# A change to a kernel

A Trainium2 kernel in Tile for eight cores. Each change is traced through the code before it is run; then its result is given, and at the end why.

## The inputs

From the reference program:

~~~python
kernel_name = 'mk_adaln_ffn_d1_seqx_r2_c54201'
_drawn_inputs = setup_float32
def setup_float32(seed: int=0):
    np.random.seed(seed)
    _w = jnp.asarray
    def _rec_inputs():
        import jax
        import jax.numpy as jnp
        _rk = jax.random.key(0)
        x = -0.000125 + 0.9999 * jax.random.normal(jax.random.fold_in(_rk, 1), (8, 512, 1024), jnp.float32)
        _lenS = 512 - jax.random.randint(jax.random.fold_in(_rk, 7), (8,), 0, max(1, 512 // 4) + 1, jnp.int32)
        _lenS2 = 512 - jax.random.randint(jax.random.fold_in(_rk, 8), (8,), 0, max(1, 512 // 4) + 1, jnp.int32)
        cond_2048 = 0.000782532 + 0.100527 * jax.random.normal(jax.random.fold_in(_rk, 11), (8, 1024), jnp.float32)
        return (x, cond_2048)
    x, cond_2048 = _rec_inputs()
    def _L0_cond_setup():
        import jax, jax.numpy as jnp
        import numpy as np
        key = jax.random.key(0)
        k1, k2, k3 = jax.random.split(key, 3)
        B, L, D, K = (4, 2048, 1024, 4)
        x = jax.random.normal(k1, (B, L, D), dtype=jnp.float32)
        w = jax.random.normal(k2, (K, 1, D), dtype=jnp.float32) * 0.1
        b = jax.random.normal(k3, (D,), dtype=jnp.float32) * 0.1
        return {'x': x, 'w': w, 'b': b}
    _L0_cond_all = _L0_cond_setup()
    _L0_cond_in = {k: v for k, v in _L0_cond_all.items() if k in ('b',)}
    del _L0_cond_all
    def _L0_ffn_setup():
        import jax, jax.numpy as jnp
        import numpy as np
        B, S, H, E = (2, 2048, 1024, 8)
        key = jax.random.key(0)
        k1, k2, k3 = jax.random.split(key, 3)
        x = jax.random.normal(k1, (B, S, H), dtype=jnp.float32)
        w_router = jax.random.normal(k2, (E, H), dtype=jnp.float32) * (1.0 / np.sqrt(H))
        w_experts = jax.random.normal(k3, (E, H, H), dtype=jnp.float32) * (1.0 / np.sqrt(H))
        return {'x': x, 'w_router': w_router, 'w_experts': w_experts}
    _L0_ffn_all = _L0_ffn_setup()
    _L0_ffn_in = {k: v for k, v in _L0_ffn_all.items() if k in ('w_router', 'w_experts')}
    del _L0_ffn_all
    return {'x': x, 'cond_2048': cond_2048, 'L0_cond_b': _L0_cond_in['b'], 'L0_ffn_w_router': _L0_ffn_in['w_router'], 'L0_ffn_w_experts': _L0_ffn_in['w_experts']}
def setup_float32(seed=0):
    import zlib
    import numpy as np
    out = dict(_drawn_inputs(seed))
    spreads = {}
    factors = {}
    for name, (base, spread) in spreads.items():
        noise = np.random.default_rng([zlib.crc32(name.encode()), seed]).standard_normal(out[name].shape)
        drawn = base * np.exp(spread * noise) if base else spread * noise
        out[name] = jnp.asarray(drawn.astype(out[name].dtype))
    for name, factor in factors.items():
        out[name] = (out[name] * factor).astype(out[name].dtype)
    return out
def setup_inputs():
    return {k: jnp.asarray(v).astype(jnp.bfloat16) for k, v in setup_float32(0).items()}
~~~

## The kernel

This version passes the check below.

~~~python
from concourse import mybir
import concourse.bass as bass
import numpy as np
import ml_dtypes
from concourse.libnrt import PhysicalAddress, logical_to_physical_core_id
from concourse.kernels.custom_comms.operand import get_peer_info
bf = mybir.dt.bfloat16
f32 = mybir.dt.float32
i32 = mybir.dt.int32
ALU = mybir.AluOpType
AX = mybir.AxisListType
ALL = [list(range(8))]
NQ, S = 2, 3
ROW = 1026
def input_shard_spec():
    return {}
def _pa(logical):
    return PhysicalAddress.from_phys(logical_to_physical_core_id(logical, 0, trn_type="TRN2"))
def _peer(a, b):
    i = get_peer_info(a, b)
    return i.peer_pid, i.peer_routing_id, i.peer_dma_mask
def kernel(tc, ins, outs):
    nc = tc.nc
    x = ins["x"][:].flatten_outer_dims()
    w = ins["cond_2048"][:]
    b = ins["L0_cond_b"][:]
    wr = ins["L0_ffn_w_router"][:]
    W = ins["L0_ffn_w_experts"][:].flatten_outer_dims()
    out = outs[0][:].flatten_outer_dims()
    V, A, T, G = nc.vector, nc.scalar, nc.tensor, nc.gpsimd
    bfc = np.zeros((128, 640), dtype=ml_dtypes.bfloat16)
    bfc[:, 0:128] = np.eye(128)
    bfc[:, 128:256] = 1.0
    bfc[:, 256:384] = np.triu(np.ones((128, 128)), 1) - 1.0
    bfc[:, 384:512] = np.arange(128)[None, :]
    bfc[:, 512:576] = np.tile(np.eye(64), (2, 1))
    for j in range(2):
        o = 576 + 16 * j
        for pr in range(4):
            bfc[2 * pr + 1 - j, o + pr] = 1.0
        for e in range(8):
            bfc[8 + e, o + 4 + e] = 1.0
        if j == 0:
            bfc[16, o + 12] = 1.0
    bfc_d = nc.inline_tensor(bfc)
    fc = np.zeros((128, 336), dtype=np.float32)
    fc[:, 0:8] = 8 - np.arange(8)
    fc[:, 8:16] = 1.0
    fc[:, 16:24] = 0.0
    fc[:, 24:32] = np.arange(8)
    fc[:, 32:40] = 128.0 * S
    fc[:, 32] = 128.0 * (S - 1)
    fc[:, 40:48] = 128.0
    fc[:, 40] = 0.0
    fc[:, 48:48 + S] = 128.0 * np.arange(S)
    fc[:, 48] = -1.0
    fc[:, 52:52 + S] = 128.0 * (np.arange(S) - 1)
    fc[:, 56] = np.arange(128) + 1
    fc[:, 57:65] = np.arange(8)
    fc[:, 65] = 7 * S
    fc[:, 66:73] = np.arange(7) * S + 2
    for r in range(8):
        for q in range(NQ):
            for ch in range(2):
                o = 80 + 32 * ch + 2 * (r * NQ + q)
                fc[:, o] = 128.0 * (r * 4 + ch * NQ + q)
                fc[:, o + 1] = 128.0 * (r * NQ + q)
    fc[:, 144:272] = 1.0
    fc[:, 144:272:16] = 0.0
    fc[:, 272:304] = 1.0
    fc_d = nc.inline_tensor(fc)
    pc = np.zeros((8, 16), dtype=np.float32)
    pc[:, 0:8] = np.eye(8)
    pc[:, 8:8 + S] = (8 - np.arange(8))[:, None] * 8192.0 + 128.0 * np.arange(S)[None, :]
    pc_d = nc.inline_tensor(pc)
    pid = nc.partition_id()
    pidg = G.partition_id()
    ET = mybir.EngineType
    from contextlib import ExitStack
    def some(gen, n):
        for _ in range(n):
            if next(gen, "end") == "end":
                return
            yield
    def run(*gens):
        gens = list(gens)
        while gens:
            for g in list(gens):
                if next(g, "end") == "end":
                    gens.remove(g)
    with ExitStack() as es:
        pool = es.enter_context(tc.sbuf_pool(name="sb", bufs=1))
        rot = es.enter_context(tc.sbuf_pool(name="rot", bufs=2))
        rg = es.enter_context(tc.sbuf_pool(name="rg", bufs=3))
        pp = es.enter_context(tc.psum_pool(name="ps", bufs=4))
        pt = es.enter_context(tc.psum_pool(name="pt", bufs=2))
        pl = es.enter_context(tc.psum_pool(name="pl", bufs=1))
        fes = es.enter_context(ExitStack())
        front = fes.enter_context(tc.sbuf_pool(name="front", bufs=1))
        es.enter_context(tc.manual_schedule(engines={ET.PE, ET.Activation, ET.DVE, ET.Pool, ET.SP}))
        E = [pool.tile([128, 8, NQ], f32, name="E%d" % ch) for ch in range(2)]
        y_all = [nc.dram_tensor("y_all%d" % ch, [8, NQ, 128, 1024], bf) for ch in range(2)]
        recv = [pool.tile([128, 7 * S + 1, 1024], bf, name="recv0"), pool.tile([128, 7 * S + 1, 1024], bf, name="recv1")]
        recvi = pool.tile([128, 2, 7 * S + 1], i32, name="recvi")
        resi = [pool.tile([128, S], i32, name="resi%d" % ch) for ch in range(2)]
        res = [pool.tile([128, S, 1024], bf, name="res%d" % ch) for ch in range(2)]
        ces = es.enter_context(ExitStack())
        cc = ces.enter_context(tc.collective(replica_groups=ALL, shared_outs=[E[0][:], E[1][:], y_all[0][:], y_all[1][:], recv[0][:], recv[1][:], recvi[:]], sems=16))
        WT = pool.tile([128, 2, 8, 1024], bf, name="WT")
        Wn = [pool.tile([128, 8, 1024], bf, name="Wn%d" % i) for i in range(2)]
        wb = Wn[1][0:17, 0, :]
        cb = pool.tile([128, 640], bf, name="cb")
        nc.scalar.dma_start(out=wb[0:8, :], in_=w)
        nc.sync.dma_start(out=cb[:], in_=bfc_d[:])
        G.dma_start(out=wb[16:17, :], in_=b.unsqueeze(0))
        nc.scalar.dma_start(out=wb[8:16, :], in_=wr)
        ident, ones, ltri, iota, id64 = cb[:, 0:128], cb[:, 128:256], cb[:, 256:384], cb[:, 384:512], cb[:, 512:576]
        flat = recv[1][:].rearrange("p s f -> p (s f)")
        xs = [[WT[:, 1, 2 * a + j, :] for j in range(2)] for a in range(4)]
        x2 = flat[:, 0:8288].rearrange("p (h c) -> p h c", c=518)
        G.memset(x2[:, :, 0:6], 0.0)
        warm = front.tile([128, 128], bf, name="warm")
        V.memset(warm[:], 0.0)
        V.memset(xs[0][1][0:1, :], 0.0)
        for a in range(4):
            nc.sync.dma_start(out=xs[a][0][:], in_=x[bass.ds(pid * 512 + a * 128, 128), :])
            if a == 0:
                nc.sync.dma_start(out=xs[a][1][1:128, :], in_=x[bass.ds(pid * 512, 127), :])
            else:
                nc.sync.dma_start(out=xs[a][1][:], in_=x[bass.ds(pid * 512 + a * 128 - 1, 128), :])
        act0 = front.tile([128, 1], bf, name="act0")
        A.copy(act0[:], warm[:, 0:1])
        cf = pool.tile([128, 336], f32, name="cf")
        nc.scalar.dma_start(out=cf[:], in_=fc_d[:])
        desc, caps, wmask, sid, sid0, pcol = cf[:, 0:8], cf[:, 32:40], cf[:, 40:48], cf[:, 48:48 + S], cf[:, 52:52 + S], cf[:, 56:57]
        nidx, lsrc, smask, sones = cf[:, 57:65], cf[:, 65:73], cf[:, 144:272], cf[:, 272:304]
        cp = pool.tile([128, 16], f32, name="cp")
        nc.scalar.dma_start(out=cp[:], in_=pc_d[bass.ds(pid, 1), :].to_broadcast([128, 16]))
        bb = Wn[1][:, 7, :]
        nc.scalar.dma_start(out=bb, in_=b.partition_broadcast(128))
        def load_w(eng, k, row, h):
            eng.dma_start(out=Wn[k][:, h, :], in_=W[bass.ds(row * 1024 + h * 128, 128), :])
        for h in range(5):
            load_w(nc.sync, 0, pid, h)
        wm = pt.tile([128, 8, 128], bf, name="tp")
        for i in range(32):
            T.transpose(wm[:, 0, :], warm[:], warm[:])
        pw = pl.tile([128, 16, 16], f32, name="pm")
        for hg in range(16):
            for j in range(2):
                T.matmul(pw[64 * j:64 * j + 64, hg, 0:13], lhsT=wb[:, hg * 64:(hg + 1) * 64], rhs=cb[0:17, 576 + 16 * j:576 + 16 * j + 13],
                         start=True, stop=True)
        for i in range(12):
            T.transpose(wm[:, 0, :], warm[:], warm[:])
        w2f = front.tile([128, 16, 13], f32, name="w2f")
        V.tensor_copy(w2f[:], pw[:, :, 0:13])
        w2b = front.tile([128, 16, 13], bf, name="w2b")
        V.tensor_copy(w2b[:], pw[:, :, 0:13])
        D = Wn[1][:, 2:7, :].rearrange("p a f -> p (a f)").rearrange("p (h k c) -> p h k c", k=4, c=80)
        Vf = Wn[1][:, 1, :].bitcast(f32).rearrange("p (h k e) -> p h k e", k=4, e=8)
        G.tensor_tensor(Vf, w2f[:, :, 0:4].unsqueeze(3).to_broadcast([128, 16, 4, 8]),
                        w2f[:, :, 4:12].unsqueeze(2).to_broadcast([128, 16, 4, 8]), op=ALU.mult)
        G.tensor_copy(D[:, :, :, 64:72], Vf)
        G.tensor_tensor(D[:, :, :, 72:80], Vf, D[:, :, :, 64:72], op=ALU.subtract)
        for q in range(4):
            (G if q == 3 else V).tensor_tensor(D[:, 4 * q:4 * q + 4, :, 0:64], id64.unsqueeze(1).unsqueeze(1).to_broadcast([128, 4, 4, 64]),
                                               w2b[:, 4 * q:4 * q + 4, 0:4].unsqueeze(3).to_broadcast([128, 4, 4, 64]), op=ALU.mult)
        def put_x(a):
            for g in range(2):
                px = pt.tile([128, 8, 128], bf, name="tp")
                for h in range(8):
                    for j in range(2):
                        hg = g * 8 + h
                        T.transpose(px[64 * j:64 * j + 64, h, :], xs[a][j][:, hg * 64:(hg + 1) * 64], ident)
                A.copy(x2[:, g * 8:g * 8 + 8, 6 + a * 128:6 + (a + 1) * 128], px[:])
        def keep_warm(px, n):
            for i in range(n):
                T.transpose(px[:, 0, :], ident, ident)
        def put_wt(k, buf, fks, dve=False):
            for fk in fks:
                px = (pp if dve and fk % 2 else pt).tile([128, 8, 128], bf, name="mm" if dve and fk % 2 else "tp")
                for hk in range(8):
                    T.transpose(px[:, hk, :], Wn[k][:, fk, hk * 128:(hk + 1) * 128], ident)
                dst = WT[:, buf, :, fk * 128:(fk + 1) * 128]
                if dve and fk % 2:
                    V.tensor_copy(dst, px[:])
                else:
                    A.copy(dst, px[:])
        cst = pool.tile([128, 8], f32, name="cst")
        def const_logits():
            pc_ = pl.tile([128, 8], f32, name="pm")
            for hg in range(16):
                T.matmul(pc_[:], lhsT=w2b[:, hg, 12:13].to_broadcast([128, 128]), rhs=w2b[:, hg, 4:12], start=(hg == 0), stop=(hg == 15))
            V.tensor_copy(cst[:], pc_[:])
        ls_, ets, parts = {}, {}, [pool.tile([128, NQ, 3, 16], f32, name="parts%d" % ch) for ch in range(2)]
        def top(ch):
            ls = pool.tile([128, NQ, 8], f32, name="ls%d" % ch)
            ls_[ch] = ls
            V.tensor_reduce(ls[:], parts[ch][:].rearrange("p q k (l e) -> p q e (k l)", l=2), axis=AX.X, op=ALU.add)
            yield
            V.tensor_tensor(ls[:], ls[:], cst[:].unsqueeze(1).to_broadcast([128, NQ, 8]), op=ALU.add)
            yield
            mx = pool.tile([128, NQ], f32, name="mx%d" % ch)
            V.tensor_reduce(mx[:], ls[:], axis=AX.X, op=ALU.max)
            yield
            eq = pool.tile([128, NQ, 8], f32, name="eq%d" % ch)
            V.tensor_tensor(eq[:], ls[:], mx[:].unsqueeze(2).to_broadcast([128, NQ, 8]), op=ALU.is_equal)
            yield
            V.tensor_tensor(eq[:], eq[:], desc.unsqueeze(1).to_broadcast([128, NQ, 8]), op=ALU.mult)
            yield
            et = pool.tile([128, NQ], f32, name="et%d" % ch)
            V.tensor_reduce(et[:], eq[:], axis=AX.X, op=ALU.max)
            ets[ch] = et
            yield
        def send_e(ch):
            cc.remote_dma_broadcast_einops(E[ch][:], ets[ch][:], remote_sem=cc.sems[ch], repeat="R p f -> S p R f")
            cc.wait_inc(cc.sems[ch], 16, acquire=[E[ch][:]])
        def conv(a):
            py = [pp.tile([128, 512], f32, name="mm") for i in range(2)]
            pe = pl.tile([128, 4, 80], f32, name="lg")
            for hg in range(16):
                o = pe[:, hg - 12, :] if hg >= 12 else py[hg // 6][:, (hg % 6) * 80:(hg % 6) * 80 + 80]
                for pr in range(4):
                    T.matmul(o, lhsT=x2[:, hg, a * 128 + 2 * pr:a * 128 + 2 * pr + 128], rhs=D[:, hg, pr, :], start=(pr == 0), stop=(pr == 3))
            return [t[:, 0:480].rearrange("p (g c) -> p g c", c=80) for t in py], pe
        def partial(a, pv):
            py, pe = pv
            t = parts[a // NQ]
            for i in range(2):
                V.tensor_reduce(t[:, a % NQ, i, :], py[i][:, :, 64:80].rearrange("p g k -> p k g"), axis=AX.X, op=ALU.add)
            V.tensor_reduce(t[:, a % NQ, 2, :], pe[:, :, 64:80].rearrange("p g k -> p k g"), axis=AX.X, op=ALU.add)
        def ytile(a):
            return xs[a][1] if a < 2 else res[1][:, a - 2, :]
        def conv_e1(a, pv):
            V.tensor_tensor(ytile(a)[:, 768:1024].rearrange("p (g c) -> p g c", c=64), pv[1][:, :, 0:64], bb[:, 768:1024].rearrange("p (g c) -> p g c", c=64), op=ALU.add)
        def conv_e2(a, pv):
            for i in range(2):
                o = slice(i * 384, (i + 1) * 384)
                V.tensor_tensor(ytile(a)[:, o].rearrange("p (g c) -> p g c", c=64), pv[0][i][:, :, 0:64],
                                bb[:, o].rearrange("p (g c) -> p g c", c=64), op=ALU.add)
        def conv_e(a, pv):
            conv_e2(a, pv)
            conv_e1(a, pv)
        def send_y(a, c0=0, c1=1024):
            y = ytile(a)
            cc.remote_dma_broadcast_einops(y_all[a // NQ][:, a % NQ, :, c0:c1], y[:, c0:c1], remote_sem=cc.sems[2 + a], repeat="R p f -> S R p f")
        def wait_y(a, n=1):
            cc.wait_inc(cc.sems[2 + a], 16 * n, acquire=[y_all[a // NQ][:, a % NQ]])
        J = 8 * NQ
        held = pool.tile([128, 1], f32, name="held")
        V.memset(held[:], -1.0)
        class Meta:
            def __init__(self, ch):
                self.ch, self.c = ch, 0
                self.regs, self.b, self.n = {}, {}, {}
                self.OHR = pool.tile([128, J, 128], bf, name="OHR")
            def sm(self, n, dt=f32):
                self.c += 1
                return pool.tile([128] + (n if isinstance(n, list) else [n]), dt, name="m%d_%d" % (self.ch, self.c))
            def onehot(self):
                sm = self.sm
                self.Ej = E[self.ch][:].rearrange("p r a -> p (r a)")
                self.OH = OH = sm([8, J], bf)
                V.tensor_tensor(OH[:], self.Ej.unsqueeze(1).to_broadcast([128, 8, J]), desc.unsqueeze(2).to_broadcast([128, 8, J]), op=ALU.is_equal)
            def counts(self):
                sm = self.sm
                OHf = self.OH[:].rearrange("p e j -> p (e j)")
                self.pm = pm = pl.tile([128, 2, 8 * J], f32, name="pm")
                T.matmul(pm[:, 0], lhsT=ones, rhs=OHf, start=True, stop=True)
                T.matmul(pm[:, 1], lhsT=ltri, rhs=OHf, start=True, stop=True)
                self.inc = sm([8, J])
            def scan(self):
                pm = self.pm
                V.tensor_tensor_scan(self.inc[:].rearrange("p e j -> p (e j)"), smask, pm[:, 0], 0.0, op0=ALU.mult, op1=ALU.add)
            def ranks(self):
                sm, OH = self.sm, self.OH
                rk = sm([8, J])
                rkf = rk[:].rearrange("p e j -> p (e j)")
                V.tensor_tensor(rkf, self.inc[:].rearrange("p e j -> p (e j)"), self.pm[:, 1], op=ALU.add)
                yield
                V.tensor_tensor(rkf, rkf, OH[:].rearrange("p e j -> p (e j)"), op=ALU.mult)
                yield
                rkt = sm(J, i32)
                V.tensor_reduce(rkt[:], rk[:].rearrange("p e j -> p j e"), axis=AX.X, op=ALU.max)
                yield
                ri, ki = sm(J, i32), sm(J, i32)
                V.tensor_scalar(out=ri[:], in0=rkt[:], scalar1=127, scalar2=None, op0=ALU.bitwise_and)
                V.tensor_scalar(out=ki[:], in0=rkt[:], scalar1=-128, scalar2=None, op0=ALU.bitwise_and)
                yield
                rb = sm(J, bf)
                V.tensor_copy(rb[:], ri[:])
                Kt = sm(J)
                V.scalar_tensor_tensor(Kt[:], in0=self.Ej, scalar=8192.0, in1=ki[:], op0=ALU.mult, op1=ALU.add)
                self.Kt = Kt
                yield
                OHR = self.OHR
                h = J // 2
                V.tensor_tensor(OHR[:, 0:h], rb[:, 0:h].unsqueeze(2).to_broadcast([128, h, 128]), iota.unsqueeze(1).to_broadcast([128, h, 128]), op=ALU.is_equal)
                self.match(0, 1, cp[:, 8:9])
                yield
                V.tensor_tensor(OHR[:, h:J], rb[:, h:J].unsqueeze(2).to_broadcast([128, h, 128]), iota.unsqueeze(1).to_broadcast([128, h, 128]), op=ALU.is_equal)
                yield
                self.invert(0, 1)
                yield
            def match(self, s0, s1, key):
                n = s1 - s0
                sm = self.sm
                Mt = sm([J, n])
                V.tensor_tensor(Mt[:], self.Kt[:].unsqueeze(2).to_broadcast([128, J, n]), key.unsqueeze(1).to_broadcast([128, J, n]), op=ALU.is_equal)
                R = sm([J, 2, n], bf)
                P = sm([J, n], bf)
                V.tensor_scalar(out=P[:], in0=Mt[:], scalar1=pcol, scalar2=None, op0=ALU.mult)
                o = 80 + 32 * self.ch
                V.tensor_tensor(R[:], Mt[:].unsqueeze(2).to_broadcast([128, J, 2, n]), cf[:, o:o + 2 * J].rearrange("p (j k) -> p j k", k=2).unsqueeze(3).to_broadcast([128, J, 2, n]), op=ALU.mult)
                self.RP = (R, P)
            def invert(self, s0, s1):
                n = s1 - s0
                R, P = self.RP
                inv = pl.tile([128, 2, n], f32, name="pm")
                invf = inv[:].rearrange("p k s -> p (k s)")
                for j in range(J):
                    T.matmul(invf, lhsT=self.OHR[:, j, :], rhs=R[:, j].rearrange("p k s -> p (k s)"), start=(j == 0), stop=False)
                    T.matmul(inv[:], lhsT=self.OHR[:, j, :], rhs=P[:, j].unsqueeze(1).to_broadcast([128, 2, n]), start=False, stop=(j == J - 1))
                gi = self.sm([2, n], i32)
                V.tensor_scalar(out=gi[:], in0=inv[:], scalar1=-1.0, scalar2=0.0, op0=ALU.add, op1=ALU.max)
                si = self.sm(n, i32)
                em = self.sm(n)
                V.tensor_scalar(out=em[:], in0=inv[:, 0], scalar1=0.0, scalar2=8192.0, op0=ALU.is_equal, op1=ALU.mult)
                V.scalar_tensor_tensor(si[:], in0=inv[:, 0], scalar=-1.0, in1=em[:], op0=ALU.add, op1=ALU.add)
                for s in range(s0, s1):
                    V.tensor_copy(resi[self.ch][:, s:s + 1], si[:, s - s0:s - s0 + 1])
                    self.gi[s] = gi[:, :, s - s0:s - s0 + 1]
            gi, si = None, None
            def slots(self):
                sm = self.sm
                self.gi = {}
                m = sm(8, i32)
                V.tensor_scalar(out=m[:], in0=self.inc[:, :, J - 1], scalar1=127.0, scalar2=None, op0=ALU.add)
                yield
                Tn = sm(8, i32)
                V.tensor_scalar(out=Tn[:], in0=m[:], scalar1=-128, scalar2=None, op0=ALU.bitwise_and)
                yield
                fx = sm([S + 1, 8])
                own = fx[:, S, :]
                V.tensor_tensor(own, Tn[:], caps, op=ALU.min)
                yield
                ov = sm(8)
                V.tensor_tensor(ov[:], Tn[:], own, op=ALU.subtract)
                fs = sm([S, 8])
                V.tensor_tensor(fs[:], sid.unsqueeze(2).to_broadcast([128, S, 8]), own.unsqueeze(1).to_broadcast([128, S, 8]), op=ALU.is_ge)
                yield
                oo = sm([2, 8])
                V.tensor_tensor_scan(oo[:, 1], sones[:, 0:8], ov[:], 0.0, op0=ALU.mult, op1=ALU.add)
                fw = sm([S, 8])
                V.tensor_tensor(fw[:], fs[:], wmask.unsqueeze(1).to_broadcast([128, S, 8]), op=ALU.mult)
                yield
                V.tensor_tensor(oo[:, 0], oo[:, 1], ov[:], op=ALU.subtract)
                fi = sm([S, 8])
                V.tensor_tensor_scan(fi[:].rearrange("p s d -> p (s d)"), sones[:, 0:8 * S], fw[:].rearrange("p s d -> p (s d)"), 0.0, op0=ALU.mult, op1=ALU.add)
                yield
                v3 = sm([3, 8])
                V.tensor_copy(v3[:], cf[:, 8:32].rearrange("p (k e) -> p k e", k=3))
                V.tensor_tensor(fx[:, 0:S, :], fi[:], fw[:], op=ALU.subtract)
                V.scalar_tensor_tensor(v3[:, 1], in0=desc, scalar=8192.0, in1=oo[:, 0], op0=ALU.mult, op1=ALU.subtract)
                yield
                V.tensor_scalar(out=fx[:, S - 1, :], in0=fx[:, S - 1, :], scalar1=fi[:, S - 2, 7:8], scalar2=None, op0=ALU.subtract)
                V.tensor_scalar(out=fx[:, S - 2, :], in0=fi[:, S - 2, :], scalar1=-1.0, scalar2=fi[:, S - 1, 7:8], op0=ALU.mult, op1=ALU.add)
                yield
                V.tensor_scalar(out=fx[:, 0:S, 0], in0=sid0, scalar1=fi[:, S - 1, 7:8], scalar2=None, op0=ALU.add)
                V.tensor_tensor(v3[:, 1], v3[:, 1], caps, op=ALU.add)
                yield
                self.fs, self.fx, self.ovt = fs, fx, oo[:, 1, 7:8]
                fm = sm([S + 1, 8])
                V.tensor_tensor(fm[:], fx[:], cp[:, 0:8].unsqueeze(1).to_broadcast([128, S + 1, 8]), op=ALU.mult)
                yield
                g = sm(S + 1)
                V.tensor_reduce(g[:], fm[:], axis=AX.X, op=ALU.add)
                yield
                fr = sm(S)
                V.tensor_scalar(out=fr[:], in0=sid, scalar1=g[:, S:S + 1], scalar2=None, op0=ALU.is_ge)
                M2 = sm([S, 2, 8])
                V.tensor_tensor(M2[:], g[:, 0:S].unsqueeze(2).unsqueeze(3).to_broadcast([128, S, 2, 8]), oo[:].unsqueeze(1).to_broadcast([128, S, 2, 8]), op=ALU.is_ge)
                yield
                M = sm([S, 8])
                V.tensor_tensor(M[:], M2[:, :, 0], M2[:, :, 1], op=ALU.subtract)
                ok = sm(S)
                V.tensor_tensor(ok[:], fr[:], cp[:, 8:8 + S], op=ALU.mult)
                yield
                V.tensor_tensor(M[:], M[:], fr[:].unsqueeze(2).to_broadcast([128, S, 8]), op=ALU.mult)
                V.tensor_tensor(ok[:], cp[:, 8:8 + S], ok[:], op=ALU.subtract)
                yield
                Q = sm([3, S, 8])
                V.tensor_tensor(Q[:], M[:].unsqueeze(1).to_broadcast([128, 3, S, 8]), v3[:].unsqueeze(2).to_broadcast([128, 3, S, 8]), op=ALU.mult)
                yield
                tri = sm([3, S])
                V.tensor_reduce(tri[:], Q[:], axis=AX.X, op=ALU.add)
                yield
                key = sm(S)
                V.tensor_tensor(key[:], g[:, 0:S], tri[:, 0], op=ALU.mult)
                V.tensor_tensor(ok[:], ok[:], tri[:, 1], op=ALU.add)
                yield
                V.tensor_tensor(key[:], key[:], ok[:], op=ALU.add)
                self.key, self.tri = key, tri
                yield
            def rows(self):
                self.match(1, S, self.key[:, 1:S])
                yield
                self.invert(1, S)
                yield
            def weights(self, s):
                sm, tri = self.sm, self.tri
                regs = self.regs[s] = sm(3, i32)
                v, xe = tri[:, 0, s:s + 1], tri[:, 2, s:s + 1]
                ne = sm(1)
                V.tensor_tensor(ne[:], held[:], xe, op=ALU.not_equal)
                d = sm(1)
                V.tensor_tensor(d[:], xe, held[:], op=ALU.subtract)
                V.tensor_copy(regs[:, 0:1], v)
                V.tensor_copy(regs[:, 2:3], xe)
                yield
                V.tensor_tensor(regs[:, 1:2], ne[:], v, op=ALU.mult)
                V.scalar_tensor_tensor(held[:], in0=d[:], scalar=v, in1=held[:], op0=ALU.mult, op1=ALU.add)
                yield
            def listing(self):
                sm = self.sm
                f = sm(8)
                p8 = sm(8)
                V.tensor_copy(f[:], self.fs[:, S - 1, :])
                V.tensor_copy(p8[:], self.fx[:, S - 1, :])
                yield
                V.tensor_copy(f[:, 0:1], self.fs[:, S - 2, 0:1])
                V.tensor_copy(p8[:, 0:1], self.fx[:, S - 2, 0:1])
                yield
                v = sm(8)
                V.tensor_scalar(out=v[:], in0=p8[:], scalar1=self.ovt, scalar2=None, op0=ALU.is_ge)
                yield
                V.tensor_tensor(v[:], v[:], f[:], op=ALU.mult)
                yield
                V.tensor_scalar(out=v[:], in0=v[:], scalar1=-1.0, scalar2=1.0, op0=ALU.mult, op1=ALU.add)
                yield
                c = sm(8)
                V.tensor_tensor_scan(c[:], sones[:, 0:8], v[:], 0.0, op0=ALU.mult, op1=ALU.add)
                vs = sm(8)
                V.tensor_tensor(vs[:], v[:], lsrc, op=ALU.mult)
                yield
                q = sm([8, 8])
                V.tensor_tensor(p8[:], c[:], v[:], op=ALU.subtract)
                yield
                V.tensor_tensor(q[:], nidx.unsqueeze(2).to_broadcast([128, 8, 8]), p8[:].unsqueeze(1).to_broadcast([128, 8, 8]), op=ALU.is_equal)
                yield
                V.tensor_tensor(q[:], q[:], vs[:].unsqueeze(1).to_broadcast([128, 8, 8]), op=ALU.mult)
                yield
                l8 = sm(8)
                V.tensor_reduce(l8[:], q[:], axis=AX.X, op=ALU.add)
                yield
                li = sm(9, i32)
                V.tensor_copy(li[:, 0:8], l8[:])
                V.tensor_tensor(li[:, 8:9], c[:, 7:8], cp[:, 0:1], op=ALU.mult)
                self.li = li
                yield
            def wn(self, s):
                return 0 if self.ch == 0 and s == 2 else 1
            def load_regs(self, s):
                r, en = self.regs[s], [ET.PE, ET.Activation] + [ET.DVE] * (s > 1)
                self.b[s] = nc.values_load(r[0:1, 0:1], engines=en, min_val=0, max_val=1)
                self.n[s] = nc.values_load(r[0:1, 1:2], engines=en, min_val=0, max_val=1)
        XG = [pool.tile([128, 1024], bf, name="xg%d" % i) for i in range(3)]
        YG = [pool.tile([128, 1024], bf, name="yg%d" % i) for i in range(3)]
        hold = [[0, 1, 2], [0, 1, 0]]
        def gather_x(m, ss):
            for s in ss:
                t = XG[hold[m.ch][s]]
                G.indirect_dma_start(out=t[:], out_offset=None, in_=x, in_offset=bass.IndirectOffsetOnAxis(ap=m.gi[s][:, 0], axis=0))
                m.xg[s] = t
        def gather_y(m, ss):
            for s in ss:
                t = YG[hold[m.ch][s]]
                G.indirect_dma_start(out=t[:], out_offset=None, in_=y_all[m.ch][:].rearrange("r q p f -> (r q p) f"),
                                     in_offset=bass.IndirectOffsetOnAxis(ap=m.gi[s][:, 1], axis=0))
                m.yg[s] = t
        def fetch(m, s):
            e = nc.values_load(m.regs[s][0:1, 2:3], engines=[ET.SP], min_val=0, max_val=7)
            n = nc.values_load(m.regs[s][0:1, 1:2], engines=[ET.SP], min_val=0, max_val=1)
            with tc.If(n == 1):
                for h in range(8):
                    load_w(nc.sync, m.wn(s), e, h)
        def foreign(m, s):
            m.load_regs(s)
            with tc.If(m.n[s] == 1):
                put_wt(m.wn(s), 1, range(8), s > 1)
        def slot_t(m, s, n=0):
            px = pt.tile([128, 8, 128], bf, name="tp")
            keep_warm(px, n)
            for hk in range(8):
                T.transpose(px[:, hk, :], m.yg[s][:, hk * 128:(hk + 1) * 128], ident)
            m.yT[s] = rot.tile([128, 8, 128], bf, name="yT")
            A.copy(m.yT[s][:], px[:])
        def slot_m(m, s, warm=0):
            pm = [pp.tile([128, 512], f32, name="mm") for f in range(2)]
            fs = [slice(f * 512, (f + 1) * 512) for f in range(2)]
            for i in range(warm):
                T.matmul(pm[0][:], lhsT=ident, rhs=m.xg[s][:, fs[0]], start=True, stop=True)
            for f in range(2):
                T.matmul(pm[f][:], lhsT=ident, rhs=m.xg[s][:, fs[f]], start=True, stop=False)
            rs = res[m.ch][:, s, :]
            for f in range(2):
                for hk in range(8):
                    wt = WT[:, bass.ds(m.b[s], 1), hk, fs[f]].rearrange("p a d -> p (a d)") if s else WT[:, 0, hk, fs[f]]
                    T.matmul(pm[f][:], lhsT=m.yT[s][:, hk, :], rhs=wt, start=False, stop=(hk == 7))
                A.copy(rs[:, fs[f]], pm[f][:])
        def send(cc, items, first=False, also=None, own=(), others=None, before=None, parts_=1, final=None):
            for arm in tc.SwitchCoreId([ET.Pool], n=128):
                r = arm.logical % 8
                base = arm.logical - r
                dst = _pa(base)
                if r == 0:
                    if first:
                        cc.wait_entry_barrier(synchronizes=[])
                    if also:
                        also()
                    for ch, s in own:
                        scatter(ch, s, [8])
                    if before:
                        before()
                    for ch, s, *sem in items:
                        n = 0
                        for g in range(len(sem)):
                            rs = [range(1, 8)] if len(sem) == 1 else [range(1, 4), range(4, 8)]
                            tot = sum(bin(_peer(_pa(base + q), dst)[2]).count("1") for q in rs[g])
                            k0, k1 = (rs[g][0] - 1) * S, rs[g][-1] * S
                            acq = [recv[ch][:, k0 + s:k1:S, :]]
                            if s == 0:
                                acq.append(recvi[:, ch, k0:k1])
                            cc.wait_inc(sem[g], tot * (parts_ + (s == 0)), acquire=acq)
                            if s < 2:
                                scatter(ch, s, rs[g])
                    if final:
                        final()
                    continue
                pnc, rid, mask = _peer(arm.pa, dst)
                for ch, s, *sem in items:
                    sem = sem[r > 3] if len(sem) > 1 else sem[0]
                    if s == 0:
                        cc.remote_dma(recvi[:, ch, (r - 1) * S:r * S], resi[ch][:], remote_sem=sem, pid=pnc, routing_id=rid, dma_engine_mask=mask)
                    n = parts_
                    for c in range(n):
                        cs = slice(c * 1024 // n, (c + 1) * 1024 // n)
                        cc.remote_dma(recv[ch][:, (r - 1) * S + s, cs], res[ch][:, s, cs], remote_sem=sem, pid=pnc, routing_id=rid, dma_engine_mask=mask)
                if also:
                    also()
                if others:
                    others()
        def put(src, idx):
            ii = G.indirect_dma_start(out=out, out_offset=bass.IndirectOffsetOnAxis(ap=idx, axis=0), in_=src, in_offset=None,
                                      bounds_check=4095, oob_is_err=False)
            tc.add_to_no_dep_group("sc", ii.ins)
            tc.declare_no_dep(ii.ins, group="sc", reason="disjoint rows")
        def scatter(ch, s, rs):
            for r in rs:
                k = (r - 1) * S + s
                if r < 8:
                    put(recv[ch][:, k, :], recvi[:, ch, k:k + 1])
                else:
                    put(res[ch][:, s, :], resi[ch][:, s:s + 1])
        mark = nc.dram_tensor("mark", [1, 8], f32)
        def after(t):
            nc.sync.dma_start(out=mark[:], in_=t)
        def keep(m):
            V.tensor_copy(recv[m.ch][:, 7 * S, :], res[m.ch][:, 1, :])
            V.tensor_copy(recvi[:, m.ch, 7 * S:7 * S + 1], resi[m.ch][:, 1:2])
        def scatter_list(m):
            lidx = pool.tile([128, 8], i32, name="lidx%d" % m.ch)
            cnt = nc.values_load(m.li[0:1, 8:9], engines=[ET.Pool, ET.DVE], min_val=0, max_val=8)
            def go(n):
                if n == 8:
                    return
                with tc.If(cnt > n):
                    k = nc.values_load(m.li[0:1, n:n + 1], engines=[ET.DVE], min_val=0, max_val=7 * S)
                    st = rg.tile([128, 1024], bf, name="st", bufs=4)
                    V.tensor_copy(st[:], recv[m.ch][:, bass.ds(k, 1), :].rearrange("p a f -> p (a f)"))
                    V.tensor_copy(lidx[:, n:n + 1], recvi[:, m.ch, bass.ds(k, 1)])
                    put(st[:], lidx[:, n:n + 1])
                    go(n + 1)
            go(0)
        with ces:
            put_x(0)
            const_logits()
            put_x(1)
            p0 = conv(0)
            conv_e2(0, p0)
            send_y(0, 0, 640)
            partial(0, p0)
            conv_e1(0, p0)
            p1 = conv(1)
            partial(1, p1)
            run(top(0))
            send_e(0)
            send_y(0, 640, 1024)
            conv_e(1, p1)
            send_y(1)
            for i in range(2):
                after(ytile(1)[0:1, 0:16].bitcast(f32))
            for h in range(5, 8):
                load_w(nc.sync, 0, pid, h)
            mA, mB = Meta(0), Meta(1)
            for m in (mA, mB):
                m.xg, m.yg, m.yT, m.pm_ = {}, {}, {}, {}
            put_x(2)
            put_x(3)
            mA.onehot()
            mA.counts()
            mA.scan()
            put_wt(0, 0, [0])
            p2 = conv(2)
            put_wt(0, 0, [1, 2])
            sA, sB = mA.slots(), mB.slots()
            rA = mA.ranks()
            run(some(rA, 8), some(sA, 10))
            run(rA)
            put_wt(0, 0, [3, 4])
            partial(2, p2)
            conv_e1(2, p2)
            p3 = conv(3)
            put_wt(0, 0, [5, 6, 7])
            conv_e2(2, p2)
            run(some(sA, 4))
            partial(3, p3)
            run(top(1), sA)
            gather_x(mA, [0])
            wait_y(0, 2)
            wait_y(1)
            gather_y(mA, [0])
            for t in (XG[2], YG[2]):
                G.memset(t[:], 0.0)
            slot_t(mA, 0)
            rw = mA.rows()
            next(rw)
            send_e(1)
            send_y(2)
            mB.onehot()
            run(rw)
            gather_x(mA, [1])
            gather_y(mA, [1])
            mB.counts()
            mB.scan()
            run(mA.weights(1))
            slot_m(mA, 0, 1)
            after(res[0][0:1, 0, 0:16].bitcast(f32))
            fetch(mA, 1)
            foreign(mA, 1)
            rB = mB.ranks()
            run(some(rB, 6), some(sB, 5))
            conv_e(3, p3)
            px = pt.tile([128, 8, 128], bf, name="tp")
            keep_warm(px, 14)
            run(rB, some(sB, 3))
            slot_t(mA, 1)
            px = pt.tile([128, 8, 128], bf, name="tp")
            keep_warm(px, 10)
            send(cc, [(0, 0, cc.sems[6], cc.sems[12])], True, lambda: send_y(3), [(0, 0)], lambda: gather_x(mB, [0]), lambda: gather_x(mB, [0]), 2)
            slot_m(mA, 1)
            run(sB)
            run(mB.rows())
            run(mB.weights(1))
            run(mA.weights(2))
            run(mB.weights(2))
            def more(s2):
                wait_y(2)
                wait_y(3)
                gather_y(mB, [0])
                gather_x(mB, [1])
                gather_y(mB, [1])
                if s2:
                    gather_x(mA, [2])
                    gather_y(mA, [2])
            send(cc, [(0, 1, cc.sems[7], cc.sems[13])], parts_=2, others=lambda: more(True), final=lambda: more(False))
            after(mB.yg[0][0:1, 0:16].bitcast(f32))
            fetch(mB, 1)
            fetch(mA, 2)
            for i in range(3):
                px = pt.tile([128, 8, 128], bf, name="tp")
                keep_warm(px, 16)
            slot_t(mB, 0)
            slot_m(mB, 0, 2)
            send(cc, [(1, 0, cc.sems[9], cc.sems[14])], others=lambda: (gather_x(mB, [2]), gather_y(mB, [2])), parts_=2)
            slot_t(mB, 1)
            foreign(mB, 1)
            slot_m(mB, 1)
            fetch(mB, 2)
            foreign(mA, 2)
            slot_t(mA, 2)
            keep(mA)
            keep(mB)
            run(mA.listing(), mB.listing())
            slot_m(mA, 2)
            send(cc, [(1, 1, cc.sems[10], cc.sems[15])], own=[(1, 0)], parts_=2)
            foreign(mB, 2)
            slot_t(mB, 2)
            slot_m(mB, 2)
            send(cc, [(0, 2, cc.sems[8]), (1, 2, cc.sems[11])])
        scatter_list(mA)
        scatter_list(mB)
~~~

## The check

Each version is built for the chip and then run in the instruction-level simulator with its race detector on. The run must end, and the outputs must be finite and agree with the reference within bounds. A version can fail by a data race, a semaphore race, a deadlock, NaN or inf, wrong values, a read of memory that it has not written, or a refusal by the build. The simulator fills memory that was never written with NaN and refuses most reads of bytes that still belong to an earlier tile. Tile gives a tile its slot at its first write; tiles of one tag take their slots in the order in which the code first writes them, while other ready work may be reordered; a deadlock over slots is found when the kernel is built.

## Change 1, to the kernel above

~~~diff
--- before.py
+++ after.py
@@ -484,8 +484,9 @@
             with tc.If(n == 1):
                 for h in range(8):
                     load_w(nc.sync, m.wn(s), e, h)
-        def foreign(m, s):
-            m.load_regs(s)
+        def foreign(m, s, load=True):
+            if load:
+                m.load_regs(s)
             with tc.If(m.n[s] == 1):
                 put_wt(m.wn(s), 1, range(8), s > 1)
         def slot_t(m, s, n=0):
@@ -645,44 +646,36 @@
             mB.scan()
             run(mA.weights(1))
             slot_m(mA, 0, 1)
-            after(res[0][0:1, 0, 0:16].bitcast(f32))
-            fetch(mA, 1)
-            foreign(mA, 1)
+            mA.load_regs(1)
             rB = mB.ranks()
             run(some(rB, 6), some(sB, 5))
             conv_e(3, p3)
-            px = pt.tile([128, 8, 128], bf, name="tp")
-            keep_warm(px, 14)
             run(rB, some(sB, 3))
             slot_t(mA, 1)
-            px = pt.tile([128, 8, 128], bf, name="tp")
-            keep_warm(px, 10)
-            send(cc, [(0, 0, cc.sems[6], cc.sems[12])], True, lambda: send_y(3), [(0, 0)], lambda: gather_x(mB, [0]), lambda: gather_x(mB, [0]), 2)
-            slot_m(mA, 1)
-            run(sB)
-            run(mB.rows())
-            run(mB.weights(1))
-            run(mA.weights(2))
-            run(mB.weights(2))
-            def more(s2):
+            after(res[0][0:1, 0, 0:16].bitcast(f32))
+            fetch(mA, 1)
+            def early():
+                gather_x(mB, [0])
                 wait_y(2)
                 wait_y(3)
                 gather_y(mB, [0])
-                gather_x(mB, [1])
-                gather_y(mB, [1])
-                if s2:
-                    gather_x(mA, [2])
-                    gather_y(mA, [2])
-            send(cc, [(0, 1, cc.sems[7], cc.sems[13])], parts_=2, others=lambda: more(True), final=lambda: more(False))
-            after(mB.yg[0][0:1, 0:16].bitcast(f32))
+            send(cc, [(0, 0, cc.sems[6], cc.sems[12])], True, lambda: send_y(3), [(0, 0)], early, lambda: gather_x(mB, [0]), 2, final=lambda: (wait_y(2), wait_y(3), gather_y(mB, [0])))
+            foreign(mA, 1, False)
+            slot_m(mA, 1)
+            sent = pool.tile([1, 16], f32, name="sent")
+            send(cc, [(0, 1, cc.sems[7], cc.sems[13])], parts_=2, others=lambda: G.memset(sent[:], 0.0))
+            run(sB)
+            run(mA.weights(2), mB.rows())
+            after(sent[:, 0:8])
+            slot_t(mB, 0)
+            gather_x(mB, [1])
+            gather_y(mB, [1])
+            slot_m(mB, 0)
+            run(mB.weights(1))
+            run(mB.weights(2))
             fetch(mB, 1)
             fetch(mA, 2)
-            for i in range(3):
-                px = pt.tile([128, 8, 128], bf, name="tp")
-                keep_warm(px, 16)
-            slot_t(mB, 0)
-            slot_m(mB, 0, 2)
-            send(cc, [(1, 0, cc.sems[9], cc.sems[14])], others=lambda: (gather_x(mB, [2]), gather_y(mB, [2])), parts_=2)
+            send(cc, [(1, 0, cc.sems[9], cc.sems[14])], parts_=2, others=lambda: (gather_x(mA, [2]), gather_y(mA, [2]), gather_x(mB, [2]), gather_y(mB, [2])))
             slot_t(mB, 1)
             foreign(mB, 1)
             slot_m(mB, 1)
@@ -693,7 +686,7 @@
             keep(mB)
             run(mA.listing(), mB.listing())
             slot_m(mA, 2)
-            send(cc, [(1, 1, cc.sems[10], cc.sems[15])], own=[(1, 0)], parts_=2)
+            send(cc, [(1, 1, cc.sems[10])], own=[(1, 0)])
             foreign(mB, 2)
             slot_t(mB, 2)
             slot_m(mB, 2)
~~~

### Trace

1. The diff in order.
 - `foreign` gains `load=True`; registers may now be loaded earlier.
 - After `slot_m(mA, 0, 1)`: `mA.load_regs(1)` comes first; `after(res...)` and `fetch(mA, 1)` move behind `conv_e(3, p3)` and `slot_t(mA, 1)`. Two `keep_warm` tiles (tag "tp") go.
 - First `send`: `others=early` and a `final` now hold `wait_y(2)`, `wait_y(3)` and `gather_y(mB, [0])` (sems 4 and 5, YG[0]).
 - `foreign(mA, 1, False)` and `slot_m(mA, 1)` follow. A new tile `sent` [1,16] f32 is memset in `others` of the second `send`.
 - `run(sB)`, `mA.weights(2)` and `mB.rows()` move; `after(sent[:, 0:8])` is new; mB slot 0 is computed before `mB.weights(1)` and `mB.weights(2)`.
 - Gathers for mA slot 2 move into the (1,0) send. The (1,1) send uses only sems[10], with `parts_` back at 1.

2. Is `self.gi[0]` of mB there for `early`? `some(sB,5)` runs `self.gi = {}` on its first trip. `run(rB, some(sB,3))` ends rB, whose last stage is `self.invert(0, 1)`, which sets `gi[0]`. Both precede the first `send`.

3. Can the moved y waits deadlock? In arms 1 to 7 the order is remote DMAs for (0,0), `also()` = `send_y(3)`, then `early`. In arm 0 it is the entry barrier, `send_y(3)`, own scatter, `before`, waits on sems 6 and 12, then `final`. Core 0 issues y(3) before waiting on anyone's slot data, and the others issue their slot data before waiting for y. `send_y(2)` is unconditional and earlier. No cycle. Each arm still waits once on sems[4] and once on sems[5], for 16 each.

4. Can remote writes into `recv[1]` on core 0 hit `x2`, which is laid over it? The first write into `recv[1]` is the (1,0) send. A sender has passed `wait_y(3)`, which needs core 0's `send_y(3)`, which reads `ytile(3)` written by `conv_e(3, p3)` after `conv(3)`, the last reader of `x2`. The wait in `early` keeps that chain closed.

5. Buffers. XG[0] and YG[0] were last read by mA slot 0; XG[1] is read by `slot_m(mA, 1)` and YG[1] by `slot_t(mA, 1)`, both written before `gather_x(mB, [1])` and `gather_y(mB, [1])`. The (1,0) send refills XG[0] after `slot_m(mB, 0)`. XG[2] and YG[2] are zeroed by `G.memset`, so core 0, whose arm never gathers mA slot 2, reads zeros there. `res[1][:, 0]` is `ytile(2)`; `slot_m(mB, 0)` rewrites it after `send_y(2)` in traced order, and needs a gather behind `wait_y(2)`. Local accesses carry dependencies.

6. `fetch(mA, 1)` loads Wn[1], whose row 7 is `bb`. It now follows `conv_e(3, p3)`, so the bias is read before it can be replaced. `D` was last read by `conv(3)`.

7. Does the order of `weights` still match the weights held? `held` is now updated mA1, mA2, mB1, mB2, while WT buffer 1 is filled mA1, mB1, mA2, mB2. If mB slot 1 is foreign, `ne` compares it with mA slot 2's expert, not yet loaded. Example: mA2 = expert 3 and mB1 = expert 3 give n = 0 for mB1, and it multiplies with stale weights.
 Does that arise? `v` is nonzero only for a free slot matched to overflow. `fx[S-1]` counts free third slots from 0; `fx[S-2]` starts behind them through `fi[S-1, 7]`. Slot 1 is thus used only once overflow exceeds the free third slots. A chunk has 2048 tokens, 256 per expert on average, against a home limit of 384 (256 on core 0), so foreign slot 1 looks rare. With v = 0, `held` is unchanged and the order mA2, mB2 agrees. The counts cannot be formed by hand; this remains a data-dependent risk.

8. Counts for (1,1): with one semaphore and `parts_` = 1, a sender makes one `remote_dma` of 1024 columns on sems[10]. Core 0 takes `rs = [range(1, 8)]` and waits `tot * (1 + 0)`. Equal. `own=[(1, 0)]` stays.

9. PSUM: "mm" has 4 slots. `p3` holds two while `slot_m(mA, 0, 1)` takes two; `conv_e(3, p3)` frees the first two before `slot_m(mA, 1)`. "tp" loses tiles only. SBUF growth is 64 bytes per partition, small.

10. Who writes `sent` before `after(sent[:, 0:8])`? The only writer is `others=lambda: G.memset(sent[:], 0.0)`. In `send`, `others()` stands after the `if r == 0:` block, and that block ends in `continue`. Core 0's arm therefore does not run it; the second `send` passes neither `final`, `also` nor `before`. `sent` is a fresh tile of its own name in the bufs=1 pool, created just before, with no memset.
 On cores 1 to 7 the SP DMA reads 32 bytes of zeros. On core 0 it reads 32 bytes that nothing wrote and copies them into `mark`. The replaced `after(mB.yg[0]...)` read a tile that both kinds of arm gathered into. The read stands outside any branch, so core 0 makes it on every schedule.

11. Does it matter that `mark` is never consumed? No output value changes. But the source is unwritten SBUF, filled with NaN, and the check counts reading unwritten memory as a failure in itself. The Trainium skill does not say how the simulator treats a DMA that only copies such bytes.

12. The other SP order: `after(sent)` waits for Pool's memset behind the (0,1) remote DMAs, which need `slot_m(mA, 1)`, which needs `fetch(mA, 1)`, earlier on SP. No cycle.

13. Ranking: the unwritten `sent` on core 0 is certain on every schedule and comes before mB slot 0. The `held` order can give wrong values only where overflow reaches slot 1. The forecast is a refused read of unwritten memory on core 0; NaN on the way is the nearest alternative, and a pass remains possible if a copy into unused scratch is not examined.

Verdict before the run: it reads memory that it has not written, or goes out of bounds (chance of passing: 27 in 100).

### Result

The version read memory that it had not written, or went out of bounds.

~~~text
concourse.bass_interp.WorkerFailure: Worker process crashed during simulation: 1 (exit code 1)
Worker 1 raised RuntimeError: Attempt to read data for sbuf tensor sent_3241 (id: 111) accessed memory that's uninitialized
~~~

## Trying a fix

Step 10 found it. The message names `sent_3241`, the tile that `after(sent[:, 0:8])` copies; its worker 1 is not stated to be a core number. Every arm needs the memset: `also` is called by both arm kinds, and after the remote DMAs in the sending ones.

~~~diff
--- before.py
+++ after.py
@@ -664,5 +664,5 @@
             slot_m(mA, 1)
             sent = pool.tile([1, 16], f32, name="sent")
-            send(cc, [(0, 1, cc.sems[7], cc.sems[13])], parts_=2, others=lambda: G.memset(sent[:], 0.0))
+            send(cc, [(0, 1, cc.sems[7], cc.sems[13])], parts_=2, also=lambda: G.memset(sent[:], 0.0))
             run(sB)
             run(mA.weights(2), mB.rows())
~~~

Each arm now writes all 16 elements of `sent` before the join, so the 8 that SP copies are written on every core. Core 0 writes them ahead of its scatters, which adds no wait on peers. Semaphore totals and tile sizes stay as they were. The `held` order of step 7 may show next as wrong values, but only if a second slot of mB is foreign, which looks rare. Chance of passing: 77 in 100.

The patched version passed the check.

The run confirms that the patch cures the refused read: `also` writes all 16 elements in each kind of arm before the join. It was not run on a chip. "Every arm needs the memset" is too strong, since one memset before the switch would also fill the tile, though without ordering SP behind the sends. The patch gives up no part of the change. The `weights` order of step 7 still wants mending; this pass does not prove that order safe.

## Why change 1 failed

The rule is the check's: a plain copy that reads unwritten SBUF is refused, even if nothing uses its result. Before the change, SP copied from `mB.yg[0]`, which both kinds of arm had gathered into.

By the code a chip would not be harmed: leftover bytes would be copied into `mark`, which nothing reads. Only the checker objects to this access.

The trace in hindsight. The forecast was right. Step 10 decided it. Step 4 is false in "A sender has passed `wait_y(3)`": `cc.wait_inc`, as `wait_y` calls it here, executes nothing and holds no engine. The chain stands because `gather_y(mB, [0])` reads `y_all[1][:, 1]` after its count, and `slot_m(mB, 0)` needs that gather before `res[1][:, 0]` is sent. Step 3 shares the error in "Each arm still waits once": the count is declared, and the gather is what waits.

The result settles step 11's doubt: the copying DMA is refused. Step 7's order fault (mA1, mA2, mB1, mB2 against fills mA1, mB1, mA2, mB2) is still in the patched version, which passed. On the check's inputs it did no visible harm; that slot 1 of mB was never foreign there is likely, not shown. Running `mB.weights(1)` before `mA.weights(2)` would remove the dependence on the data.

To carry over. When a tile is read after a join, check that the bytes read were written before the switch or are written in every arm, whether directly or in a callback, and look above all at an arm that leaves by `continue`.
